# A change to a kernel

A Trainium2 kernel in raw Bass. Each change is traced through the code before it is run; then its result is given, and at the end why.

## The inputs

From the reference program:

~~~python
kernel_name = 'mk_decoder_postln_d1_seqx_r2_d645f7'
~~~

The reference program's inputs, by name, type and shape:

~~~text
x: float32 [32, 100, 512]
ctx_1024: float32 [32, 722, 512]
L0_attn_Wq: float32 [512, 512]
L0_attn_Wk: float32 [512, 512]
L0_attn_Wv: float32 [512, 512]
L0_attn_Wo: float32 [512, 512]
L0_attn_bo: float32 [512]
L0_attn_w: float32 [16]
L0_attn_v: float32 [16]
L0_xattn_Wq: float32 [512, 512]
L0_xattn_bq: float32 [512]
L0_xattn_Wk: float32 [512, 512]
L0_xattn_bk: float32 [512]
L0_xattn_Wv: float32 [512, 512]
L0_xattn_bv: float32 [512]
L0_xattn_Wo: float32 [512, 512]
L0_xattn_bo: float32 [512]
L0_ffn_w_gate: int32 [1536, 512]
L0_ffn_w_up: int32 [1536, 512]
L0_ffn_w_down: int32 [512, 1536]
~~~

## The kernel

This version passes the check below. Parts that the changes do not touch are left out, as marked.

~~~python
from contextlib import ExitStack
import math
# ... lines 3 to 8 stand in the diff
KD = D // P
KF = F // P
N = B * T
GT = 640
NG = N // GT
TT = GT // P
HALF = GT // 2
# ... lines 16 to 31 left out
def wait(eng, sem, value):
    if isinstance(value, int) and value <= 0:
        return
    eng.wait_ge(sem, value)
# ... lines 36 to 38 left out
def later(g):
    return not isinstance(g, int) or g > 0
def col(base, width):
    return slice(base, base + width) if isinstance(base, int) else bass.ds(base, width)
# ... lines 43 to 50 left out
class Split:
    def __init__(self, sb, name, shape):
        self.parts = [sb(name + "_high", shape, F32R), sb(name + "_low", shape, F32R)]
    def __getitem__(self, part):
        return self.parts[part]
def split_weights(raws, targets, staging, sem_loaded, sem_high, sem_low, present=0):
# ... lines 57 to 59 left out
    def load(sp, which=every):
# ... lines 61 to 64 left out
    def high(act, which=every, chunks=range(KD)):
        for n in which:
            for k in chunks:
                wait(act, sem_loaded[n % 2], loaded(n))
                act.activation(targets[n][0][:, k, :], staging[n % 2][:, k, :], ACT.Copy).then_inc(sem_high, 1)
    def low(dve, which=every, chunks=range(KD)):
        for n in which:
            for k in chunks:
                wait(dve, sem_high, KD * n + k + 1)
                wait(dve, sem_loaded[n % 2], loaded(n))
                dve.tensor_tensor(targets[n][1][:, k, :], staging[n % 2][:, k, :],
                                  targets[n][0][:, k, :].bitcast(F32), ALU.subtract).then_inc(sem_low, 1)
    return load, high, low
def phase_self_attention(nc, sem, passed, xT, wq, wk, wv, w, v, v_d, rows_d, o_d, x, bo, bq, x1_d, cq_d, raws, cross_w,
                         w_gate, w_up, w_down, biggest, ctxT):
    next_w = raws[0:2]
    HALVES = 2 * KD
    UNITS = 2 * HALVES + TT
# ... lines 83 to 86 left out
    RING = 3
# ... lines 88 to 97 left out
    with ExitStack() as ctx, ExitStack() as of_attention, ExitStack() as of_units, ExitStack() as of_outputs:
        def sb(name, shape, dt=F32):
            return of_attention.enter_context(nc.sbuf_tensor("A_" + name, shape, dt))
        def right(held, name, shape, dt=F32):
            return held.enter_context(nc.sbuf_tensor(name, shape, dt, side="right"))
        def unit_sb(name, shape, dt=F32):
            return right(of_units, "A_" + name, shape, dt)
        def out_sb(name, shape, dt=F32):
            return right(of_outputs, "C_" + name, shape, dt)
# ... lines 107 to 112 left out
        W = [Split(unit_sb, n, [P, KD, D]) for n in ("wq", "wk", "wv")]
        wv_raw = unit_sb("wv_raw", [P, KD, D])
        xraw = unit_sb("xraw", [P, KD, GT])
        xs = [Split(unit_sb, f"x{i}", [P, KD, GT]) for i in range(2)]
# ... lines 117 to 131 left out
        late_turned = nc.alloc_sbuf_tensor_at("A_late_turned", [P, BLOCKS, H, 32], F32, offset=nc.sbuf_base)
# ... lines 133 to 156 left out
        def block_of(r):
            h = 0 if r < HALVES else 1
            r -= 0 if h == 0 else HALVES + 2
# ... lines 160 to 162 left out
        def slot(s, i):
            first, last = units_before(s), units_before(s + 1)
            return range(min(first + i, last), min(first + i + 1, last) if i < 3 else last)
# ... lines 166 to 175 left out
        def beyond(n):
            first = n * HALF // T * T
            return first + T - n * HALF if n % RING == 0 and 0 < first < n * HALF else 0
        def last_unit(b):
            g, r = divmod(b * T + T - 1, GT)
            return UNITS * g + (HALVES - 1 if r < HALF else 2 * HALVES + 1)
# ... lines 182 to 188 left out
        oraw, os = out_sb("oraw", [P, KD, GT]), Split(out_sb, "o", [P, KD, GT])
        xb = out_sb("xb", [P, TT, D])
        stats = [out_sb(f"stats{i}", [P, 6]) for i in range(2)]
        mv = [out_sb(f"mv{i}", [P, 2]) for i in range(2)]
        var_eps = [out_sb(f"var_eps{i}", [P, 1]) for i in range(2)]
        rstd = [out_sb(f"rstd{i}", [P, 1]) for i in range(2)]
# ... lines 195 to 197 left out
        late_wq = Split(lambda n, shape, dt: right(of_outputs, n, shape, dt), "cross_wq", [P, KD, D])
        r = [out_sb(f"r{i}", [P, D]) for i in range(2)]
        early_wo = Split(lambda n, shape, dt: right(of_outputs, n, shape, dt), "self_wo", [P, KD, D])
        norm_w = [early_wo, late_wq]
        of_attention.close()
        x1s = Split(out_sb, "x1s", [P, KD, GT])
# ... lines 204 to 211 stand in the diff
        ps_q = [ps_s[:, 2, :], ps_s[:, 3, :], ps_t[:, :], ps_o[:, :]]
        b_loaded = sem("C_b_loaded")
        w_loaded_c = [sem("C_w_loaded0"), sem("C_w_loaded1")]
# ... lines 215 to 225 left out
        biggest_done = sem("C_biggest_done")
        assert KD <= NG - 1
        with nc.Block() as block:
            c_load, c_high, c_low = split_weights([r.rearrange("(k p) n -> p k n", p=P) for r in raws], norm_w + cross,
                                                  [t[:, :, :] for t in staging], w_loaded_c, w_high_c, w_low_c, present=2)
            @block.sync
            def _(sp):
                x_cols = xT.rearrange("(k p) t -> p k t", p=P)
                o_tiled = o_d.rearrange("(m p) t -> p m t", p=P)
                def load_x(g):
# ... lines 236 to 238 left out
                    sp.dma_start(xraw[:, :, :], x_cols[:, :, col(g * GT, GT)]).then_inc(x_loaded, 16)
                def store_unit(u):
                    g, r = divmod(u, UNITS)
                    if r in V_UNIT:
                        n = TT * g + V_UNIT.index(r)
                        sp.wait_ge(unit_out, u + 1)
                        sp.dma_start(v_d[col(n * P, P), :], v_out[n % V_RING]).then_inc(v_stored[n % V_RING], 16)
                def load_v(b):
# ... lines 247 to 249 left out
                    sp.dma_start(vs[b % 3][:, :], v_d[col(b * T, T), :]).then_inc(v_loaded[b % 3], 16)
# ... lines 251 to 261 left out
                def store_o(b):
                    sp.wait_ge(o_done, b + 1)
                    sp.dma_start(o_tiled[:, :, col(b * T, T)], oo[b % 2][:, :, :]).then_inc(o_stored[b % 2], 16)
                def load_o(g, halves=(0, 1)):
                    for h in halves:
                        tiles = FIRST_TILES[h]
                        sp.wait_ge(o_low, TT * (g - 1) + tiles.stop)
                        first, end = tiles.start * P, tiles.stop * P
                        sp.dma_start(oraw[:, :, first:end],
                                     o_d.rearrange("(k p) t -> p k t", p=P)[:, :, g * GT + first:g * GT + end])\
                          .then_inc(o_loaded[h], 16)
                def load_x1(g, halves=(0, 1)):
                    for h in halves:
                        tiles = FIRST_TILES[h]
                        sp.wait_ge(r_done, TT * (g - 1) + tiles.stop)
                        first, end = tiles.start * P, tiles.stop * P
                        sp.dma_start(xb[:, tiles.start:tiles.stop, :],
                                     x[g * GT + first:g * GT + end, :].rearrange("(i p) n -> p i n", p=P))\
                          .then_inc(xb_loaded[h], 16)
                def store(g):
                    sp.wait_ge(x1_done, TT * (g + 1))
                    sp.dma_start(x1_d[col(g * GT, GT), :].rearrange("(i p) n -> p i n", p=P), x1[:, :, :])\
                      .then_inc(x1_stored, 16)
                def store_q(g):
                    for m in range(KD):
                        sp.wait_ge(qf_done, QU * g + 2 * (m + 1))
                        sp.dma_start(cq_d.rearrange("(m p) t -> p m t", p=P)[:, m, col(g * GT, GT)],
                                     qo[:, m, :]).then_inc(q_stored, 16)
                def load_ints(g):
                    for j, w in enumerate((w_gate, w_up, w_down)):
                        wait(sp, biggest_done, 3 * (g - 1) + j + 1)
                        if j < 2:
                            src, dst = w[col(g * P, P), :], ints[j][:, :]
                        else:
                            src = w[col(g * (KF // KD * P), KF // KD * P), :].rearrange("(a p) n -> p a n", p=P)
                            dst = ints[j][:, :].rearrange("p (a n) -> p a n", n=D)
                        sp.dma_start(dst, src).then_inc(int_loaded[j], 16)
                for h in range(2):
# ... lines 300 to 302 left out
                    sp.dma_start(xraw[:, :, h * HALF:(h + 1) * HALF], x_cols[:, :, col(h * HALF, HALF)])\
# ... lines 304 to 316 left out
                for a in range(4):
                    sheared = bass.AP(tensor=rows_d.tensor, offset=a * T * 2 * T + T - 1,
# ... lines 319 to 321 left out
                for m in range(4):
                    sp.dma_start(staging[0][HD * m:HD * (m + 1), :, :],
                                 next_w[0][col(m * P, P), :].rearrange("(j d) n -> d j n", j=4)).then_inc(next_loaded, 16)
# ... lines 325 to 374 left out
                for g in range(NG - 1):
# ... lines 376 to 383 left out
                    if g == 2:
                        sp.wait_ge(w_low_c, 4 * KD)
                        for k in range(KD):
                            sp.dma_start(ctx0_raw[k], ctxT.rearrange("b (k p) t -> b p k t", p=P)[0, :, k, :])\
# ... lines 388 to 391 left out
            def _(pool):
# ... lines 393 to 398 left out
                def split_x(g, k):
# ... lines 400 to 404 left out
                    pool.tensor_tensor(xs[g % 2][1][:, k, :], xraw[:, k, :], xs[g % 2][0][:, k, :].bitcast(F32),
                                       ALU.subtract).then_inc(x_low, 1)
# ... lines 407 to 423 left out
                def low_o(g, i):
# ... lines 425 to 427 left out
                    pool.tensor_tensor(os[1][:, :, cols], oraw[:, :, cols], os[0][:, :, cols].bitcast(F32),
                                      ALU.subtract).then_inc(o_low, 1)
# ... lines 430 to 438 left out
                pool.tensor_tensor(xs[0][1][:, :, second], xraw[:, :, second], xs[0][0][:, :, second].bitcast(F32),
                                   ALU.subtract).then_inc(x_low, 1)
# ... lines 441 to 464 left out
                for g in range(NG):
                    for i in range(TT):
# ... lines 467 to 469 left out
                        pool.tensor_tensor(rstd[n % 2][:, :], var_eps[n % 2][:, :], minus_half[:, :], ALU.pow)\
# ... lines 471 to 473 left out
                        elif g < 2:
# ... lines 475 to 477 left out
                        add_bias(g + 1, 1)
                    if 1 <= g < NG - 1:
                        for i in range(TT):
# ... lines 481 to 489 stand in the diff
            def _(act):
                def high_w(n, k):
                    if n == 0:
                        act.wait_ge(wq_loaded[k], 16)
                        tile = slice(k * P, (k + 1) * P)
                        act.activation(W[0][0][:, :, tile], staging[0][:, :, tile], ACT.Copy).then_inc(w_high, 1)
# ... lines 496 to 498 left out
                    act.activation(W[n][0][:, k, :], raw[:, k, :], ACT.Copy).then_inc(w_high, 1)
# ... lines 500 to 504 left out
                def take_unit(u):
                    g, r = divmod(u, UNITS)
                    act.wait_ge(unit_done, u + 1)
                    if r in V_UNIT:
                        n = TT * g + V_UNIT.index(r)
                        wait(act, v_stored[n % V_RING], 16 * (n // V_RING))
                        act.activation(v_out[n % V_RING], ps_u[u % 3][:, 0:D], ACT.Copy).then_inc(unit_out, 1)
# ... lines 512 to 515 left out
                    first = half % RING * HALF
                    if beyond(half):
                        act.activation(qk[which][:, m, RING * HALF:RING * HALF + beyond(half)],
                                       ps_u[u % 3][:, 0:beyond(half)], ACT.Copy)
                    act.activation(qk[which][:, m, first:first + HALF], ps_u[u % 3][:, 0:HALF], ACT.Copy).then_inc(unit_out, 1)
# ... lines 521 to 528 left out
                def take_result(b):
                    act.wait_ge(pv_done, b + 1)
                    wait(act, o_stored[b % 2], 16 * (b // 2))
                    act.activation(oo[b % 2][:, :, :], ps_o[:, :].rearrange("p (m t) -> p m t", m=QUADS)[:, :, 0:T],
                                   ACT.Copy).then_inc(o_done, 1)
                def high_o(g, i):
# ... lines 535 to 537 left out
                    act.activation(os[0][:, :, cols], oraw[:, :, cols], ACT.Copy).then_inc(o_high, 1)
                def high_x1(g, i):
# ... lines 540 to 545 left out
                    act.activation(turned_x1(g)[0][:, :, i * P:(i + 1) * P],
                                   ps_tx[n % 2].rearrange("p (k c) -> p k c", k=KD), ACT.Copy).then_inc(th_done, 1)
                act.wait_ge(first_loaded[0], 16)
                for k in range(KD):
                    act.activation(xs[0][0][:, k, 0:HALF], xraw[:, k, 0:HALF], ACT.Copy).then_inc(first_high, 1)
# ... lines 551 to 559 left out
                for s in range(B + 3):
# ... lines 561 to 573 left out
                    if s in WO_STEP:
                        act.wait_ge(next_loaded, 64)
                        c_high(act, [0], [WO_STEP.index(s)])
# ... lines 577 to 582 left out
                    if s == B + 1:
                        act.wait_ge(xwq_loaded, 16)
                        c_high(act, [1])
# ... lines 586 to 588 left out
                for g in range(NG):
# ... lines 590 to 594 left out
                    if g == 0:
                        act.wait_ge(b_freed, 1)
                        act.wait_ge(pv_done, B)
# ... lines 598 to 604 stand in the diff
                def low_w(n):
                    for k in range(KD):
                        dve.wait_ge(w_high, KD * n + k + 1)
                        if n == 0:
                            dve.wait_ge(wq_loaded[k], 16)
                            tile = slice(k * P, (k + 1) * P)
                            dve.tensor_tensor(W[0][1][:, :, tile], staging[0][:, :, tile],
                                              W[0][0][:, :, tile].bitcast(F32), ALU.subtract).then_inc(w_low, 1)
# ... lines 613 to 615 left out
                        dve.tensor_tensor(W[n][1][:, k, :], raw[:, k, :], W[n][0][:, k, :].bitcast(F32),
                                          ALU.subtract).then_inc(w_low, 1)
# ... lines 618 to 659 left out
                def low_o(g, i):
# ... lines 661 to 663 left out
                    dve.tensor_tensor(os[1][:, :, cols], oraw[:, :, cols], os[0][:, :, cols].bitcast(F32),
                                      ALU.subtract).then_inc(o_low, 1)
                def normalise(n):
# ... lines 667 to 671 left out
                    dve.tensor_scalar(x1[:, n % TT, :], r[n % 2][:, :], mv[n % 2][:, 0:1], rstd[n % 2][:, 0:1],
                                      ALU.subtract, ALU.mult).then_inc(x1_done, 1)
                def norm_tile(g, i):
# ... lines 675 to 681 left out
                    dve.bn_stats(stats[s][:, :], r[s][:, :]).then_inc(stat_done, 1)
                    wait_apart(dve, stat_done, n + 1, passed)
                    dve.bn_aggr(mv[s][:, :], stats[s][:, :]).then_inc(mv_done, 1)
                    dve.wait_ge(mv_done, n + 1)
                    dve.tensor_scalar(var_eps[s][:, :], mv[s][:, 1:2], EPS, None, ALU.add).then_inc(eps_done, 1)
# ... lines 687 to 690 left out
                def low_x1(g, i):
                    n = TT * g + i
                    dve.wait_ge(th_done, n + 1)
                    dve.tensor_tensor(turned_x1(g)[1][:, :, i * P:(i + 1) * P],
                                      ps_tx[n % 2].rearrange("p (k c) -> p k c", k=KD),
                                      turned_x1(g)[0][:, :, i * P:(i + 1) * P].bitcast(F32), ALU.subtract)\
                       .then_inc(tl_done, 1)
                def look_at_ints(g, j):
                    dve.wait_ge(int_loaded[j], 16 * g + 16)
                    if g == 0:
                        dve.tensor_reduce(biggest[:, j:j + 1], ints[j][:, :], AX.X, ALU.max,
                                          apply_absolute_value=True).then_inc(biggest_done, 1)
# ... lines 703 to 706 left out
                    dve.wait_ge(biggest_done, 3 * (g - 1) + j + 1)
                    dve.tensor_tensor(biggest[:, j:j + 1], biggest[:, j:j + 1], piece_max[:, j:j + 1], ALU.max)\
                       .then_inc(biggest_done, 1)
# ... lines 710 to 722 left out
                for k in range(KD):
                    dve.wait_ge(first_high, k + 1)
                    dve.tensor_tensor(xs[0][1][:, k, 0:HALF], xraw[:, k, 0:HALF], xs[0][0][:, k, 0:HALF].bitcast(F32),
                                      ALU.subtract).then_inc(first_low, 1)
# ... lines 727 to 733 left out
                for s in range(1, B + 2):
# ... lines 735 to 748 left out
                    if s - 1 in WO_STEP:
                        dve.wait_ge(next_loaded, 64)
                        c_low(dve, [0], [WO_STEP.index(s - 1)])
# ... lines 752 to 765 left out
                c_low(dve, [1], range(2))
                norm_tile(0, 3)
                low_o(1, 2)
                c_low(dve, [1], range(2, KD))
# ... lines 770 to 780 left out
            def _(pe):
# ... lines 782 to 803 left out
                def scores(b):
                    pe.wait_ge(unit_out, last_unit(b) + 1)
                    wait(pe, rel_done, b)
                    first = in_ring(b * T)
                    for m in range(QUADS):
                        for j in range(4):
                            r = slice(HD * j, HD * (j + 1))
                            last = pe.matmul(ps_s[0:T, j, m * T:(m + 1) * T], qk[0][r, m, first:first + T], qk[1][r, m, first:first + T],
# ... lines 812 to 849 left out
                def between(s, i):
# ... lines 851 to 854 left out
                    elif i < 3:
# ... lines 856 to 884 left out
    return cross, ident, minus_half, *largest, ctx0, q_stored
def phase_cross_and_feed_forward(nc, sem, passed, ctxT, cq_d, held, bk, bv, o_d, x1_d, wo, bo, w_gate, w_up, w_down, biggest, out):
    ST = -(-S // P)
    LAST = S - (ST - 1) * P
# ... lines 889 to 895 stand in the diff
    QB = T // BLOCKS
    RUN = ST * 32
    FOURS = (B - 2) // 4
    FOURTH_V_STEP = (5, 7, 8, 9, 11)
    TAIL_STEP = (-2, 1, 2, 3, 6, 6, 9, 9)
    FULL = S - LAST
    THIRD = 32
# ... lines 903 to 912 left out
    TURNED_FREE = {5: QUADS * B - 2, 16: QUADS * B - 1}
    FC = F // KD
    CONVERT_AT = {0: (2,), 1: (3,), 2: (4,), 9: (5,), 11: (6,), 13: (7,), 15: (8,), 17: (9,), 19: (10,), 21: (11,)}
# ... lines 916 to 922 stand in the diff
                self.at, self.end = start, end
            def __call__(self, name, shape, dt=F32):
                held = nc.alloc_sbuf_tensor_at(name, shape, dt, offset=self.at)
                self.at += -(-4 * math.prod(shape[1:]) // 32) * 32
                assert self.at <= self.end
                return held
        rest_size = 104512
        rest_at = (nc.sbuf_usable_end - rest_size) // 32 * 32
# ... lines 931 to 942 stand in the diff
        qs = rest("D_queries", [P, QUADS, BLOCKS, 32])
        vs = [rest("D_values0", [P, ST, D]), None]
        e = [rest(f"D_e{i}", [P, 2, ST * P]) for i in range(2)]
# ... lines 946 to 951 left out
        even = Region(even_at, odd_at)
        acts = Split(even, "E_acts", [P, KD, GT])
        acts_raw = Region(even.at - 4 * KD * GT, even.at)("E_acts_raw", [P, KD, GT])
        bo_b = even("E_bo_b", [P, D])
        middle = Region(raw_at, rest_at)
# ... lines 957 to 975 stand in the diff
        hidden = Region(rest_at, nc.sbuf_usable_end)
        hs = Split(hidden, "E_hidden", [P, KF, GT])
        late_at = hidden.at
# ... lines 979 to 990 left out
        with ExitStack() as of_attention:
            ps_p = [of_attention.enter_context(nc.psum_tensor(f"D_ps_p{i}", [P, 512], F32)) for i in range(2)]
        ps_d, ps_y = psum("E_ps_d"), psum("E_ps_y")
# ... lines 994 to 1000 stand in the diff
        s_done, max_done, exp_done = sem("D_s_done"), sem("D_max_done"), sem("D_exp_done")
        left_bank = sem("D_left_bank")
        inv_done, turn_done = sem("D_inv_done"), sem("D_turn_done")
# ... lines 1004 to 1013 left out
        def of_four(b):
            return (b - 2) // 4, (b - 2) % 4 if 2 <= b < 4 * FOURS + 2 else None
# ... lines 1016 to 1023 left out
        for q in range(FOURS):
# ... lines 1025 to 1041 left out
        turn, unit_count, before = {}, {}, []
# ... lines 1043 to 1050 left out
        def wait_bank(pe, *item):
# ... lines 1052 to 1061 left out
            elif kind == "v":
# ... lines 1063 to 1066 left out
        int_loaded = [sem(f"E_int_loaded{i}") for i in range(SLOTS)]
        int_done = sem("E_int_done")
        all_max, flagged = sem("E_all_max"), sem("E_flagged")
        bo_loaded = sem("E_bo_loaded")
        o_loaded = sem("E_o_loaded")
        o_high, o_low = sem("E_o_high"), sem("E_o_low")
        x1_loaded, x1b_done = [sem("E_x1_loaded0"), sem("E_x1_loaded1")], sem("E_x1b_done")
        y_done, t_done, th_done, tl_done = (sem("E_" + n) for n in ("y_done", "t_done", "th_done", "tl_done"))
        gu_done, silu_done, h_done, hh_done, hl_done = (sem("E_" + n) for n in
                                                        ("gu_done", "silu_done", "h_done", "hh_done", "hl_done"))
        d_done = sem("E_d_done")
        sum_done = {n: sem("E_sum_" + n) for n in "ab"}
        stat_done = {n: sem("E_stat_" + n) for n in "ab"}
        mv_done = {n: sem("E_mv_" + n) for n in "ab"}
        eps_done = {n: sem("E_eps_" + n) for n in "ab"}
        rstd_done = {n: sem("E_rstd_" + n) for n in "ab"}
        normed = {n: sem("E_norm_" + n) for n in "ab"}
# ... lines 1084 to 1091 left out
        def slot_count(g, i):
            return (TT - i % 2 + 1) // 2 * g + i // 2
        def piece(n):
            if n < 2 * KD:
                return (w_gate, w_up)[n % 2].rearrange("(k p) n -> p k n", p=P)[:, :, n // 2 * FC:(n // 2 + 1) * FC]
            k = (n - 2 * KD) * (KF // KD)
            return w_down[k * P:(k + KF // KD) * P, :].rearrange("(a p) n -> p a n", p=P)
# ... lines 1099 to 1105 stand in the diff
            @block.sync
            def _(sp):
                c_rows = ctxT.rearrange("b (k p) t -> b p k t", p=P)
                o_rows = o_d.rearrange("(m p) t -> p m t", p=P)
                q_rows = cq_d.rearrange("(m p) t -> p m t", p=P)
# ... lines 1111 to 1125 stand in the diff
                def store(b):
                    sp.wait_ge(o_done, QUADS * (b + 1))
                    sp.dma_start(o_rows[:, :, col(b * T, T)], oo[b % 2][:, :, :]).then_inc(stored[b % 2], 16)
# ... lines 1129 to 1137 left out
                def load_o(g):
                    if later(g):
                        sp.wait_ge(o_low, split_before(g))
                    sp.dma_start(oraw[:, :, :], eo_rows[:, :, col(g * GT, GT)]).then_inc(o_loaded, 16)
                def load_x1(g, i):
                    if i % 2 == 0 or later(g) or i > 1:
                        wait(sp, sum_done["a"], TT * g + i - (0 if i == 0 else 1))
                    src = x1_d.rearrange("(t p) n -> t p n", p=P)
                    n = TT * g + i
                    sp.dma_start(x1b[i % 2][:, :], src[n] if isinstance(n, int) else
                                 src[bass.ds(n, 1)].rearrange("a p n -> (a p) n")).then_inc(x1_loaded[i % 2], 16)
# ... lines 1149 to 1155 left out
                def load_first_outputs():
                    sp.wait_ge(u_done, max(unit_count[i] for i in unit_count if i[1] == B - 2))
                    sp.wait_ge(c_low, KD * B)
# ... lines 1159 to 1168 left out
                load_ctx(1, 1)
                sp.wait_ge(q_stored, 64 * NG)
                load_q(0)
# ... lines 1172 to 1178 stand in the diff
                        move(QUADS * b - 1)
                    if b + 2 < B:
# ... lines 1181 to 1206 stand in the diff
                load_weights(2)
                load_weights(3)
                load_o(1)
# ... lines 1210 to 1231 left out
            def _(pool):
                def normalise_first(s):
                    pool.wait_ge(inv_done, 2 * s + 1)
                    head = e[s % 2][:, 0, 0:S]
# ... lines 1236 to 1240 left out
                    pool.tensor_copy(qs[:, m, :, 0:QB], qraw[:, m, :].rearrange("p (a q) -> p a q", a=BLOCKS))\
                        .then_inc(q_done, 1)
                def split_piece(b, k):
# ... lines 1244 to 1269 stand in the diff
                    pool.wait_ge(eps_done[name], n + 1)
                    wait(pool, normed[name], n)
                    pool.tensor_tensor(rstd[name][:, :], var_eps[name][:, :], minus_half[:, :], ALU.pow)\
                        .then_inc(rstd_done[name], 1)
                def low_h(g):
                    for u in range(HU):
                        n, (c, h) = HU * g + u, unit(u)
                        if not later(g) and u == 0:
                            pool.wait_ge(turn_done, 2 * STEPS)
                        if not later(g) and u in TURNED_FREE:
# ... lines 1280 to 1283 left out
                        pool.tensor_tensor(hs[1][:, c, cols], gated[u % 2][:, :], hs[0][:, c, cols].bitcast(F32),
                                           ALU.subtract).then_inc(hl_done, 1)
                def low_of(target, source, sem_high, k, sem_low):
                    pool.wait_ge(sem_high, k + 1)
                    pool.tensor_tensor(target[1][:, k, :], source[:, k, :], target[0][:, k, :].bitcast(F32),
                                       ALU.subtract).then_inc(sem_low, 1)
# ... lines 1290 to 1295 left out
                pool.memset(tails_raw[:, :, :], 0.0).then_inc(t_clear, 1)
                pool.wait_ge(q_stored, 64 * NG)
                for i in range(2):
                    pool.memset(fourth[i][:, :], 0.0).then_inc(consts, 1)
                    pool.memset(e[i][:, :, S:ST * P], 0.0).then_inc(consts, 1)
# ... lines 1301 to 1306 left out
                for s in range(-PAIRS, MAIN):
# ... lines 1308 to 1313 left out
                    for q, k, low in tail_at.get(s, []):
                        split_tails(q, k, low)
# ... lines 1316 to 1337 left out
            def _(act):
                def take_keys(b, u):
                    m, (first, end) = u // 2, HALVES[u % 2]
                    act.wait_ge(u_done, unit_count["k", b, u])
                    wait(act, s_done, QUADS * (b - 1) + m + 1)
                    act.activation(ks[:, m, first:end], bank("k", b, u)[:, 0:end - first], ACT.Identity,
                                   bias=bk_c[:, m:m + 1]).then_inc(k_done, 1)
                def take_values(b, i):
                    rows = P if i < ST - 1 else LAST
# ... lines 1347 to 1349 left out
                    act.activation(vs[b % 2][0:rows, i, :], bank("v", b, i)[0:rows, 0:D], ACT.Copy).then_inc(v_done, 1)
                    if shares(b) and i == ST - 1:
                        q, j = of_four(b)
                        first = THIRD * j
                        size = min(THIRD, LAST - first)
                        act.activation(fourth[q % 2][first:first + size, :],
                                       bank("v", b, i)[P - THIRD:P - THIRD + size, 0:D], ACT.Copy).then_inc(v_done, 1)
# ... lines 1357 to 1362 left out
                def normalise_second(s):
                    act.wait_ge(inv_done, 2 * s + 2)
                    head = e[s % 2][:, 1, 0:S]
                    act.activation(head, head, ACT.Copy, scale=inv[:, 2 * (s % 2) + 1:2 * (s % 2) + 2])\
# ... lines 1367 to 1375 left out
                act.sem_inc(c_high, KD)
# ... lines 1377 to 1396 left out
                def high_o(g):
                    act.wait_ge(o_loaded, 16 * g + 16)
                    if later(g):
                        act.wait_ge(gu_done, HU * g)
                    for i in range(TT):
                        cols = slice(i * P, (i + 1) * P)
                        act.activation(acts[0][:, :, cols], oraw[:, :, cols], ACT.Copy).then_inc(o_high, 1)
                def high_x2(g, i):
                    act.wait_ge(t_done, TT * g + i + 1)
                    act.activation(acts[0][:, :, i * P:(i + 1) * P],
                                   ps_t[i % 2][:, :].rearrange("p (k c) -> p k c", k=KD), ACT.Copy)\
                       .then_inc(th_done, 1)
                def silu_and_high(g, convert):
                    def high(u):
                        c, h = unit(u)
                        if not later(g) and u == 0:
# ... lines 1413 to 1416 left out
                        act.activation(hs[0][:, c, h * HALF:(h + 1) * HALF], gated[u % 2][:, :], ACT.Copy)\
                           .then_inc(hh_done, 1)
                    for u in range(HU):
# ... lines 1420 to 1428 left out
                        if not later(g):
# ... lines 1430 to 1432 left out
                def high_of(target, source, sem_loaded, k, sem_high):
                    act.wait_ge(sem_loaded, 16)
                    act.activation(target[0][:, k, :], source[:, k, :], ACT.Copy).then_inc(sem_high, 1)
# ... lines 1436 to 1446 left out
                def with_weights(tile):
                    def convert(n):
                        act.wait_ge(int_loaded[n % SLOTS], 16 * (n // SLOTS) + 16)
                        act.activation(tile[n][:, :], w_int[n][:, :], ACT.Copy).then_inc(int_done, 1)
# ... lines 1451 to 1473 left out
            def _(dve):
# ... lines 1475 to 1498 left out
                dve.sem_inc(c_low, KD)
# ... lines 1500 to 1520 left out
                def add_and_stats(name, n, add):
# ... lines 1522 to 1524 left out
                    dve.bn_stats(stats[name][:, :], r[name][:, :]).then_inc(stat_done[name], 1)
                    wait_apart(dve, stat_done[name], n + 1, passed)
                    dve.bn_aggr(mv[name][:, :], stats[name][:, :]).then_inc(mv_done[name], 1)
                    dve.wait_ge(mv_done[name], n + 1)
                    dve.tensor_scalar(var_eps[name][:, :], mv[name][:, 1:2], EPS, None, ALU.add)\
                       .then_inc(eps_done[name], 1)
                def normalise(name, n, dst):
                    dve.wait_ge(rstd_done[name], n + 1)
                    dve.tensor_scalar(dst, r[name][:, :], mv[name][:, 0:1], rstd[name][:, 0:1],
                                      ALU.subtract, ALU.mult).then_inc(normed[name], 1)
# ... lines 1535 to 1539 left out
                def third_sum(g, i, down=ps_d):
                    n = TT * g + i
                    dve.wait_ge(d_done, n + 1)
                    add_and_stats("b", n, lambda dst: dve.scalar_tensor_tensor(
                        dst, down[:, :], FSCALE, x2[:, i, :], ALU.mult, ALU.add))
                def third_norm(g, i):
                    wait(dve, out_stored[i % 2], 16 * slot_count(g, i))
                    normalise("b", TT * g + i, y[i % 2][:, :])
                def low_o(g):
                    for i in range(TT):
# ... lines 1550 to 1552 left out
                        dve.tensor_tensor(acts[1][:, :, cols], oraw[:, :, cols], acts[0][:, :, cols].bitcast(F32),
                                          ALU.subtract).then_inc(o_low, 1)
                def low_x2(g, i):
# ... lines 1556 to 1558 left out
                    dve.tensor_tensor(acts[1][:, :, i * P:(i + 1) * P],
                                      ps_t[i % 2][:, :].rearrange("p (k c) -> p k c", k=KD),
                                      acts[0][:, :, i * P:(i + 1) * P].bitcast(F32), ALU.subtract)\
                       .then_inc(tl_done, 1)
                def gate(g):
                    for u in range(HU):
# ... lines 1565 to 1571 left out
                        if not later(g) and u in RESULT_AT:
                            take_result(RESULT_AT[u])
                def body(g):
                    gate(g)
                    low_o(g + 1)
                    for i in range(TT):
# ... lines 1578 to 1580 left out
                        normalise("a", TT * (g + 1) + i, x2[:, i, :])
# ... lines 1582 to 1617 left out
            def _(pe):
                def keys_unit(b, u):
                    m, (first, end) = u // 2, HALVES[u % 2]
                    if u == 0:
                        pe.wait_ge(c_low, KD * (b + 1))
                    wait_bank(pe, "k", b, u)
                    products(pe, bank("k", b, u)[:, 0:end - first], SPLIT, KD,
                             lambda a, k: W[0][a][:, k, m * P:(m + 1) * P],
                             lambda a, k: cs[b % 2][a][:, k, first:end]).then_inc(u_done, 1)
                def values_unit(b, i):
                    rows = P if i < ST - 1 else LAST
                    wait_bank(pe, "v", b, i)
                    if shares(b) and i == ST - 1:
                        pe.wait_ge(t_low, KD * (of_four(b)[0] + 1))
# ... lines 1632 to 1639 left out
                def scores(quad):
# ... lines 1641 to 1646 left out
                    def part(j, a):
                        first, end = a * PART, min(a * PART + PART, S)
# ... lines 1649 to 1775 left out
def build_decoder(nc, x, xT, ctxT, a_wq, a_wk, a_wv, a_wo, a_bo, a_w, a_v,
                  x_wq, x_bq, x_wk, x_bk, x_wv, x_bv, x_wo, x_bo, w_gate, w_up, w_down, out):
    with ExitStack() as ctx:
        def sem(name):
            return ctx.enter_context(nc.semaphore(name))
# ... lines 1781 to 1784 left out
        o_d, x1_d = dram("self_o", [D, N]), dram("x1", [N, D])
        cq_d, co_d = dram("cross_q", [D, N]), dram("cross_o", [D, N])
        biggest = ctx.enter_context(nc.sbuf_tensor("biggest", [P, 3], F32))
        with ExitStack() as outer:
# ... lines 1789 to 1792 left out
            phase_cross_and_feed_forward(nc, sem, passed, ctxT, cq_d, held, x_bk, x_bv, co_d, x1_d, x_wo, x_bo,
# ... lines 1794 to 1824 left out
~~~

## The check

Each version is built for the chip and then run in the instruction-level simulator with its race detector on. The run must end, and the outputs must be finite and agree with the reference within bounds. A version can fail by a data race, a semaphore race, a deadlock, NaN or inf, wrong values, a read of memory that it has not written, or a refusal by the build. The simulator fills memory that was never written with NaN and refuses most reads of bytes that still belong to an earlier tile. The race detector takes semaphore waits and drains, with what follows from them, as order. Queue order serves between TensorE's matmuls and transposes, except in the row-tile case below; on another engine it does not order a compute instruction's write after an earlier compute instruction's read, whatever the distance. It also counts as data races, when nothing orders them, two engines on one PSUM bank and 32-partition quadrant, reads included; two matmuls from different row tiles of one tiling mode into one bank and quadrant; and two Pool instructions in which different Q7 cores both read or both write the same 16 partitions, the cores being counted from each operand's start partition. A wait on an engine's compute instruction covers its earlier compute instructions. Most reads of SBUF or PSUM bytes last written under another tensor's name are refused, padding included.

## Change 1, to the kernel above

~~~diff
--- before.py
+++ after.py
@@ -3,6 +3,7 @@
 import concourse.bass as bass
 from concourse import mybir
 B, T, S, D, H = 32, 100, 722, 512, 16
+ROW = 768
 HD = D // H
 F = 1536
 P = 128
@@ -204,8 +205,8 @@
         ints = [out_sb(f"ints{j}", [P, F], I32) for j in range(3)]
         cross = [Split(cross_w, n, [P, KD, D]) for n in ("cross_wk", "cross_wv")]
         ctx_at = nc.sbuf_base
-        ctx0 = Split(lambda n, shape, dt: nc.alloc_sbuf_tensor_at(n, shape, dt, offset=ctx_at + (n[-3:] == "low") * 4 * KD * S),
-                     "D_ctx0", [P, KD, S])
+        ctx0 = Split(lambda n, shape, dt: nc.alloc_sbuf_tensor_at(n, shape, dt, offset=ctx_at + (n[-3:] == "low") * 4 * KD * ROW),
+                     "D_ctx0", [P, KD, ROW])
         ctx0_raw = [staging[k // 2][:, :, :].rearrange("p k n -> p (k n)")[:, k % 2 * S:(k % 2 + 1) * S] for k in range(KD)]
         ctx0_loaded, ctx0_high, ctx0_low = sem("C_ctx0_loaded"), sem("C_ctx0_high"), sem("C_ctx0_low")
         ps_y, ps_tx = ps_a, [ps_s[:, 0, :], ps_s[:, 1, :]]
@@ -481,9 +482,10 @@
                             low_o(g + 1, i)
                     if 1 <= g < 3:
                         c_low(pool, [g + 1])
+                pool.wait_ge(biggest_done, 3 * KD)
                 for k in range(KD):
                     pool.wait_ge(ctx0_high, k + 1)
-                    pool.tensor_tensor(ctx0[1][:, k, :], ctx0_raw[k], ctx0[0][:, k, :].bitcast(F32), ALU.subtract)\
+                    pool.tensor_tensor(ctx0[1][:, k, 0:S], ctx0_raw[k], ctx0[0][:, k, 0:S].bitcast(F32), ALU.subtract)\
                         .then_inc(ctx0_low, 1)
                 pool.wait_ge(ctx0_low, KD)
             @block.scalar
@@ -598,7 +600,7 @@
                         c_high(act, [2, 3])
                 act.wait_ge(ctx0_loaded, 16 * KD)
                 for k in range(KD):
-                    act.activation(ctx0[0][:, k, :], ctx0_raw[k], ACT.Copy).then_inc(ctx0_high, 1)
+                    act.activation(ctx0[0][:, k, 0:S], ctx0_raw[k], ACT.Copy).then_inc(ctx0_high, 1)
                 act.wait_ge(ctx0_high, KD)
             @block.vector
             def _(dve):
@@ -889,7 +891,7 @@
     PARTS = 3
     PART = -(-S // PARTS)
     BANK_HALF = 256
-    HALVES = ((0, 362), (362, S))
+    HALVES = ((0, ROW // 2), (ROW // 2, S))
     PAIRS = H // 2
     KU = 2 * QUADS
     BLOCKS = P // 32
@@ -916,7 +918,7 @@
     with ExitStack() as ctx:
         W, ident, minus_half, biggest1, biggest_all, inexact, ctx0, q_stored = held
         every_weight = 2 * 2 * KD * D * 4
-        one_ctx = 2 * KD * S * 4
+        one_ctx = 2 * KD * ROW * 4
         low = nc.sbuf_base - every_weight
         class Region:
             def __init__(self, start, end):
@@ -931,12 +933,12 @@
         inputs = Region(nc.sbuf_base, rest_at)
         even_at, odd_at = inputs.at, inputs.at + one_ctx
         inputs.at = odd_at
-        cs = [ctx0, Split(inputs, "D_ctx1", [P, KD, S])]
+        cs = [ctx0, Split(inputs, "D_ctx1", [P, KD, ROW])]
         raw_at = inputs.at
-        craw = [inputs(f"D_craw{i}", [P, S]) for i in range(2)]
-        tails_raw = inputs("D_tails_raw", [P, KD, 3 * P])
         tails = Split(inputs, "D_tails", [P, KD, 3 * P])
         fourth = [inputs(f"D_values_fourth{i}", [P, D]) for i in range(2)]
+        craw = [inputs(f"D_craw{i}", [P, S]) for i in range(2)]
+        tails_raw = inputs("D_tails_raw", [P, 2, 3 * P])
         rest = Region(rest_at, nc.sbuf_usable_end)
         ks = rest("D_keys", [P, QUADS, S])
         qraw = rest("D_qraw", [P, QUADS, T])
@@ -957,19 +959,18 @@
         wos = Split(middle, "E_wo", [P, KD, D])
         wo_raw = Region(middle.at - 4 * KD * D, middle.at)("E_wo_raw", [P, KD, D])
         x1b = [middle(f"E_x1b{i}", [P, D]) for i in range(2)]
-        first_x1 = [*x1b, None, None, middle("E_x1_last", [P, D])]
-        r = {"a": middle("E_r_a", [P, D])}
+        r = {"a": even("E_r_a", [P, D])}
         y = [middle(f"E_y{i}", [P, D]) for i in range(2)]
-        first_x1[2:4] = y
-        stats = {n: even("E_stats_" + n, [P, 6]) for n in "ab"}
-        mv = {n: even("E_mv_" + n, [P, 2]) for n in "ab"}
-        var_eps = {n: even("E_var_eps_" + n, [P, 1]) for n in "ab"}
-        rstd = {n: even("E_rstd_" + n, [P, 1]) for n in "ab"}
+        stats = {n: middle("E_stats_" + n, [P, 6]) for n in "ab"}
+        mv = {n: middle("E_mv_" + n, [P, 2]) for n in "ab"}
+        var_eps = {n: middle("E_var_eps_" + n, [P, 1]) for n in "ab"}
+        rstd = {n: middle("E_rstd_" + n, [P, 1]) for n in "ab"}
         EARLY = 5
         PIECES = 3 * KD
         first, odd = Region(low, even_at), Region(odd_at, raw_at)
         oraw = first("E_oraw", [P, KD, GT])
         x2 = first("E_x2", [P, TT, D])
+        first_x1 = [t[:, :] for t in (*x1b, *y)] + [x2[:, TT - 1, :]]
         r["b"] = odd("E_r_b", [P, D])
         gated = [odd(f"E_gated{i}", [P, HALF]) for i in range(2)]
         early_at = first.at, odd.at
@@ -994,7 +995,7 @@
         b_loaded, consts = sem("D_b_loaded"), sem("D_consts")
         c_loaded = [sem("D_c_loaded0"), sem("D_c_loaded1")]
         c_high, c_low = sem("D_c_high"), sem("D_c_low")
-        t_loaded, t_high, t_low = sem("D_t_loaded"), sem("D_t_high"), sem("D_t_low")
+        t_loaded, t_high, t_low = [sem("D_t_loaded0"), sem("D_t_loaded1")], sem("D_t_high"), sem("D_t_low")
         t_clear = sem("D_t_clear")
         q_loaded, q_done = sem("D_q_loaded"), sem("D_q_done")
         u_done, k_done, v_done = sem("D_u_done"), sem("D_k_done"), sem("D_v_done")
@@ -1099,7 +1100,7 @@
         def split_before(g):
             return KD + TT * (g - 1) if isinstance(g, int) else g * TT + (KD - TT)
         def x1_rows(g, i):
-            return (x1b[i % 2] if later(g) else first_x1[i])[:, :]
+            return x1b[i % 2][:, :] if later(g) else first_x1[i]
         def place(t, n):
             return t[n][:, :].rearrange("p (k n) -> p k n", n=FC if n < 2 * KD else D)
         with nc.Block() as block:
@@ -1111,15 +1112,16 @@
                 def load_ctx(b, k):
                     wait(sp, c_low, KD * b + k - 1)
                     sp.dma_start(craw[k % 2][:, :], c_rows[b, :, k, :]).then_inc(c_loaded[k % 2], 16)
-                def load_tails(q):
-                    wait(sp, t_low, KD * q)
+                def load_tails(q, k):
+                    n = KD * q + k
+                    wait(sp, t_low, n - 1)
                     for i in range(3):
-                        sp.dma_start(tails_raw[:, :, i * P:i * P + LAST], c_rows[4 * q + 2 + i, :, :, FULL:S])\
-                          .then_inc(t_loaded, 16)
+                        sp.dma_start(tails_raw[:, k % 2, i * P:i * P + LAST], c_rows[4 * q + 2 + i, :, k, FULL:S])\
+                          .then_inc(t_loaded[k % 2], 16)
                     for i in range(3):
                         first, end = FULL + THIRD * i, min(FULL + THIRD * (i + 1), S)
-                        sp.dma_start(tails_raw[:, :, (i + 1) * P - THIRD:(i + 1) * P - THIRD + end - first],
-                                     c_rows[4 * q + 5, :, :, first:end]).then_inc(t_loaded, 16)
+                        sp.dma_start(tails_raw[:, k % 2, (i + 1) * P - THIRD:(i + 1) * P - THIRD + end - first],
+                                     c_rows[4 * q + 5, :, k, first:end]).then_inc(t_loaded[k % 2], 16)
                 def load_q(b):
                     wait(sp, q_done, QUADS * b)
                     sp.dma_start(qraw[:, :, :], q_rows[:, :, col(b * T, T)]).then_inc(q_loaded, 16)
@@ -1172,7 +1174,8 @@
                 load_ctx(1, 2)
                 load_ctx(1, 3)
                 sp.wait_ge(t_clear, 1)
-                load_tails(0)
+                load_tails(0, 0)
+                load_tails(0, 1)
                 for b in range(B - 1):
                     load_q(b + 1)
                     if b > 0:
@@ -1181,26 +1184,34 @@
                         load_ctx(b + 2, 0)
                         load_ctx(b + 2, 1)
                     move(QUADS * b)
+                    if b % 4 == 1 and b // 4 < FOURS:
+                        load_tails(b // 4, 3)
                     if b > 0:
                         store(b - 1)
                     if b + 2 == B:
                         load_first_outputs()
                     if b % 4 == 3 and (b + 1) // 4 < FOURS:
-                        load_tails((b + 1) // 4)
+                        load_tails((b + 1) // 4, 0)
+                        load_tails((b + 1) // 4, 1)
                     move(QUADS * b + 1)
                     if b + 2 < B:
                         load_ctx(b + 2, 2)
                         load_ctx(b + 2, 3)
                     move(QUADS * b + 2)
+                    if b % 4 == 0 and b // 4 < FOURS:
+                        load_tails(b // 4, 2)
                 last = QUADS * B - 1
                 move(last - 4)
                 sp.dma_start(bo_b[:, :], bo.rearrange("(a n) -> a n", a=1).broadcast_to([P, D])).then_inc(bo_loaded, 16)
-                for i in range(TT):
-                    sp.dma_start(first_x1[i][:, :], x1_d[col(i * P, P), :]).then_inc(x1_loaded[i % 2], 16)
+                def load_first_x1(i):
+                    sp.dma_start(first_x1[i], x1_d[col(i * P, P), :]).then_inc(x1_loaded[i % 2], 16)
+                for i in range(TT - 1):
+                    load_first_x1(i)
                 move(last - 3)
                 store(B - 2)
                 move(last - 2)
                 sp.wait_ge(u_done, len(unit_count))
+                load_first_x1(TT - 1)
                 load_weights(0)
                 load_weights(1)
                 move(last - 1)
@@ -1244,26 +1255,23 @@
                     if k == 0:
                         wait(pool, u_done, max((unit_count[i] for i in unit_count if i[1] == b - 2), default=0))
                     wait_apart(pool, c_loaded[k % 2], 32 * (b - 1) + 16 * (k // 2) + 16, passed)
-                    pool.tensor_copy(cs[b % 2][0][:, k, :], craw[k % 2][:, :]).then_inc(c_high, 1)
+                    pool.tensor_copy(cs[b % 2][0][:, k, 0:S], craw[k % 2][:, :]).then_inc(c_high, 1)
                     pool.wait_ge(c_high, KD * b + k + 1)
-                    pool.tensor_tensor(cs[b % 2][1][:, k, :], craw[k % 2][:, :],
-                                       cs[b % 2][0][:, k, :].bitcast(F32), ALU.subtract).then_inc(c_low, 1)
+                    pool.tensor_tensor(cs[b % 2][1][:, k, 0:S], craw[k % 2][:, :],
+                                       cs[b % 2][0][:, k, 0:S].bitcast(F32), ALU.subtract).then_inc(c_low, 1)
                 def split_tails(q, k, low):
                     if k == 0 and not low:
                         wait(pool, u_done, unit_count["v", 4 * q, ST - 1] if q else 0)
-                        pool.wait_ge(t_loaded, 96 * (q + 1))
                     if not low:
-                        pool.tensor_copy(tails[0][:, k, :], tails_raw[:, k, :]).then_inc(t_high, 1)
+                        pool.wait_ge(t_loaded[k % 2], 96 * (2 * q + k // 2 + 1))
+                        pool.tensor_copy(tails[0][:, k, :], tails_raw[:, k % 2, :]).then_inc(t_high, 1)
                     else:
                         pool.wait_ge(t_high, KD * q + k + 1)
-                        pool.tensor_tensor(tails[1][:, k, :], tails_raw[:, k, :], tails[0][:, k, :].bitcast(F32),
+                        pool.tensor_tensor(tails[1][:, k, :], tails_raw[:, k % 2, :], tails[0][:, k, :].bitcast(F32),
                                            ALU.subtract).then_inc(t_low, 1)
                 last = QUADS * B - 1
                 def add_bias(g, i):
-                    if later(g):
-                        pool.wait_ge(x1_loaded[i % 2], 16 * slot_count(g, i) + 16)
-                    else:
-                        pool.wait_ge(x1_loaded[i % 2], 16 * slot_count(1, i % 2))
+                    pool.wait_ge(x1_loaded[i % 2], 16 * (slot_count(g, i) + 1 if later(g) or i == TT - 1 else (TT - 1) // 2))
                     rows = x1_rows(g, i)
                     pool.tensor_tensor(rows, rows, bo_b[:, :], ALU.add).then_inc(x1b_done, 1)
                 def rstd_of(name, n):
~~~

### Trace

1. Diff inventory.
- `ROW = 768` is new; `ctx0` and `D_ctx1` widen from S=722 to ROW, and their writers take `0:S`.
- Pool gains `pool.wait_ge(biggest_done, 3 * KD)`.
- `HALVES` becomes (0,384),(384,722), and `one_ctx` uses ROW.
- `tails` and `fourth` move ahead of `craw` and `tails_raw`, and `tails_raw` shrinks from KD slots to 2.
- `r["a"]` goes to `even`, the small statistics go to `middle`, and `first_x1[4]` becomes `x2[:, 4, :]`.
- `t_loaded` becomes a pair; `load_tails` works per (q,k) at new places in SP's stream.
- The fifth x1 load comes later, and the `add_bias` count changes.

2. Widths. One part is 4·4·768 = 12288 bytes and a split is 24576. The low part's offset `4 * KD * ROW` and `one_ctx` agree, so `cs[0]` ends at `odd_at`. Columns 722..767 have no writer. `keys_unit` reads `first:end` with end at most 722, and 384 columns fit a 512-column bank. The value products (lines 1632 to 1639) are left out; the printed `rows = LAST` form uses 82 rows of the last strip. No printed read reaches the padding.

3. Does the wider `ctx0` touch live bytes in the first phase? It grows by 1472 bytes, and `ints` are the last right-hand tensors and so the lowest. The new wait sits before Pool writes the low part. `load_ints` waits `3 * (g - 1) + j + 1`, so each (g,j) raises `biggest_done` once, and KD rounds give 12 = `3 * KD`. DVE raises it after its reads. The high half ends 12288 bytes in, below the growth. That wait closes the overlap.

4. Space, from `inputs` start: `cs` 49152, `tails` to 61440, `fourth` to 65536, `craw` 2·2912 to 71360, `tails_raw` 3072 to 74432. Formerly the sum was 46208+5824+6144+12288+4096 = 74560, so the region shrinks. `even`: acts 20480, bo_b 2048, r_a 2048 = 24576, exactly its limit, and `assert self.at <= self.end` admits equality. `middle` reaches 65536+4096+4096+256 = 73984. All fit.

5. New overlays. `E_wo` now covers `tails` and `fourth`, and `wo_raw` covers bytes 8192..16384, including both `fourth` tensors. Is `fourth` still read when outputs load? Its last reading batch is 4·6+5 = 29. At b=30 SP runs `store(29)`, which waits `o_done` ≥ 120, before `load_first_outputs()`. Results of batch 29 follow its value products, so those reads have ended. `tails` was read by units up to batch 28, covered by the `u_done` wait for B-2.

6. `x1b` and `y` now lie over `craw` and `tails_raw`. `load_first_outputs` waits `c_low` ≥ `KD * B`, after Pool's final context piece. The last tails piece serves batch 26, and Pool's order there rests on lines left out, but PE waits `t_low` before the sharing values unit, and `u_done` is waited too. `r_a` is written by sums that follow these loads, and the statistics only after those sums.

7. `x2[:, 4, :]` is at low+18432..20480, inside the value weights, which start at low+16384. `sp.wait_ge(u_done, len(unit_count))` stands before `load_first_x1(TT - 1)`, so every unit reading them has finished. The DMA writes under E_x2's own name before Pool's add. The later normalise overwrites it after a wait on `rstd_done`, which follows the sum through the statistics chain.

8. Tails by hand. n = 4q+k and the wait is `t_low` ≥ n-1. For (0,0),(0,1) it is absent; (0,2) waits 1, (0,3) waits 2, (1,0) waits 3, (1,1) waits 4, (6,3) waits 26. Each covers the last reader of slot k%2. Loaded counts: six DMAs make 96, and k=0,1 of q=0 wait 96; k=2,3 wait 192; q=6, k=3 waits 96·14, which is all of them. One batch per parity is in flight. Columns 82..95 keep the memset zero in both slots, as do the last strip's end columns.

9. Can the later tails loads stall the ring? (0,2) follows `move(2)` and (0,3) follows `move(4)` in b=1. Pool's schedule has entries 6,6,9,9 for the last two pieces. If step s normalises heads before its tails, quads 2 and 4 (steps 4,5 and 8,9) are ready in time. The body of `move` and lines 1308 to 1313 are left out, so a cycle is possible but not shown.

10. First x1 loads. SP issues i=0..3 after `move(last - 4)`, then i=4 after `move(last - 2)` and the `u_done` wait. Parity 0 receives i=0, 2 and 4, totalling 48; parity 1 receives 32. New Pool waits: for i=0 and i=2, 16·(TT-1)//2 = 32 on `x1_loaded[0]`; for i=4, 16·3 = 48; for i=1 and 3, 32. The old value for parity 0 was `slot_count(1, 0)` = 3, or 48, which was every load outstanding.

11. Can i=4's increments meet the wait for 32? The Trainium skill's DMA page says a DMA's sixteen increments arrive as engines finish, that two in-flight DMAs on one semaphore can let a count pass before the earlier has landed, and that HWDGE may post part at once. SP waits on no `x1_loaded` or `x1b_done` between i=2 and i=4. The printed waits between them are `move`, `store(B - 2)` and `u_done`, none of which names those loads. So i=0 complete plus part of i=2 plus part of i=4 can make 32, and Pool then adds the bias to `y[0]` before its data has landed.

12. What could order it? Only Pool having passed `add_bias(0, 0)` and `add_bias(0, 2)` before a normalisation that `move(last - 2)` needs. The calls lie in lines left out. No printed line places them there.

13. Weighing: layouts, tails counts and overlays close. The strongest open fault is the wait for 32 on `x1_loaded[0]` with a third unordered load on it, a semaphore race; behind it stands a possible stall of the tails loads. A pass would need Pool's unseen placement to order the biases before `load_first_x1(TT - 1)`. The forecast leans to a semaphore race, with real doubt.

Verdict before the run: it fails with a semaphore race (chance of passing: 46 in 100).

### Result

The version failed with a semaphore race.

~~~text
SemaphoreRace: SP (I-10316) increments semaphore 228:E_x1_loaded0 from 32 to 48 and is not ordered after Pool (I-12204)'s wait for it >= 32, which can be met by SP (I-10281) (incremented it to 16), SP (I-10283) (incremented it to 32) and also by SP (I-10283) (incremented it to 32) and this update: on hardware the wait may pass after either.
~~~

## Trying a fix

Step 11 found it. On `E_x1_loaded0`, I-10281 and I-10283 make 16 and 32; I-10316, `load_first_x1(TT - 1)`, makes 48. Pool's wait I-12204 for 32 comes from the new count in `add_bias`. SP must see 32 before it issues I-10316.

~~~diff
--- before.py
+++ after.py
@@ -1212,4 +1212,5 @@
                 move(last - 2)
                 sp.wait_ge(u_done, len(unit_count))
+                sp.wait_ge(x1_loaded[0], 32)
                 load_first_x1(TT - 1)
                 load_weights(0)
~~~

SP's wait can be met only by the whole loads of tiles 0 and 2, so the fifth load's increment follows every increment that Pool's wait for 32 counts. Those two loads are already issued and need nothing more, so no new cycle arises. Odd tiles total 32, and the next group's loads wait on `sum_done["a"]`. A data race hidden in the new overlays remains the main risk. Chance of passing: 86 in 100.

The patched version passed the check.

The run confirms that SP's wait for 32 removes the race and that the check meets no other fault; the patched version was not run on a chip. It cures the fault and keeps the whole change. The fifth load, and what SP issues after it, gives up any overlap with tiles 0 and 2 still in flight. "SP must see 32" is too strong: ordering the fifth load after Pool's wait, for instance through `x1b_done`, would also remove the race, provided that Pool reaches that wait without needing anything SP issues later; the lines that place it are left out.

## Why change 1 failed

The deciding rule is the Trainium skill's DMA page: loads in flight on one semaphore can fill a count before an earlier one has landed. Before the change, every group-0 wait on that semaphore asked for 16·`slot_count(1, 0)` = 48, the whole total of its loads. The change lowers it to 32 for tiles 0 and 2, and orders the fifth load after neither that wait nor the two loads that it counts. A chip could therefore add the bias to `x1b[0]` or `y[0]` too early; this was not run there.

The trace in hindsight. Step 11 decided it, on step 10's counts. Step 12 left open whether unprinted calls order Pool's wait before the fifth load; the result shows that nothing does. Its "Only", and the "would need" of step 13, are too narrow: an order after the two counted loads is also safe, and the patch uses that one. Step 9's possible stall of the tails loads rested on the left-out `move` and Pool schedule; the patched version keeps those loads and passes, so it has no such stall under the check. Steps 2 and 6 also leaned partly on left-out value products and Pool order, and the same passing run meets no fault there.

To carry over. When a wait counts only some of the DMA loads that share a semaphore, check that every load it does not count is ordered after that wait or after the loads it counts, or has its own semaphore.
